# A change to a kernel

A Trainium2 kernel in raw Bass. Each change is traced through the code before it is run; then its result is given, and at the end why.

## The inputs

From the reference program:

~~~python
kernel_name = 'mk_adj_resnorm_d2_adj_r2_05a495'
~~~

The reference program's inputs, by name, type and shape:

~~~text
x: float32 [64, 128, 128]
adj: float32 [128, 128]
L0_gnn_Wg0: float32 [128, 128]
L0_gnn_bg0: float32 [128]
L0_gnn_Wg1: float32 [128, 128]
L0_gnn_bg1: float32 [128]
L0_gnn_Wih: float32 [4, 512, 128]
L0_gnn_Whh: float32 [4, 512, 128]
L0_gnn_bih: float32 [4, 512]
L0_gnn_bhh: float32 [4, 512]
L1_gnn_W1: float32 [256, 128]
L1_gnn_b1: float32 [256]
L1_gnn_g1: float32 [256]
L1_gnn_be1: float32 [256]
L1_gnn_W2: float32 [128, 256]
L1_gnn_b2: float32 [128]
L1_gnn_g2: float32 [128]
L1_gnn_be2: float32 [128]
~~~

## The kernel

This version passes the check below. Parts that the changes do not touch are left out, as marked.

~~~python
import concourse.bass as bass
from concourse import mybir
from concourse.alu_op_type import AluOpType as ALU
from contextlib import ExitStack
from dataclasses import dataclass
import math
F32 = mybir.dt.float32
F32R = mybir.dt.float32r
ACT = mybir.ActivationFunctionType
AX = mybir.AxisListType
B, T, D = 64, 128, 128
HID = 256
HALVES = HID // D
GATES = 4
I, F, G, O = range(GATES)
SKIPS = 4
NB = 4
COLS = NB * T
SLOTS = 2
CHUNKS = B // NB
EPS = 1e-5
FUNCS = {I: ACT.Sigmoid, F: ACT.Sigmoid, G: ACT.Tanh, O: ACT.Sigmoid}
ROW_BIH, ROW_BHH = 0, SKIPS * GATES
# ... lines 24 to 30 left out
NROWS = ROW_BE2 + 1
@dataclass(frozen=True)
class Windows:
    b0: int
# ... lines 35 to 38 left out
    def cols(self):
        return self.nb * self.nw
def chunk_pairs():
    half = B // 2
    p2 = [Windows(b0, half, w0, 16) for b0 in (0, half) for w0 in (0, 16)] + [Windows(0, B, w0, 8) for w0 in range(32, T // 2, 8)]
    p3 = [Windows(0, B, w0, 7) for w0 in range(0, 28, 7)] + [Windows(b0, half, 28, 14) for b0 in (0, half)]
    p4 = [Windows(b0, half, w0, 16) for b0 in (0, half) for w0 in (0, 16)]
    return [(p, chunks[n:n + SLOTS]) for p, chunks in ((2, p2), (3, p3), (4, p4)) for n in range(0, len(chunks), SLOTS)]
def gates_of(step):
    return [I, G, O] if step == 0 else [I, G, F, O]
PAIRS = chunk_pairs()
GATES_BEFORE = [sum(len(gates_of(s)) for q, _ in PAIRS[:n] for s in range(q)) for n in range(len(PAIRS) + 1)]
STEPS_BEFORE = [sum(q for q, _ in PAIRS[:n]) for n in range(len(PAIRS) + 1)]
CARRIES_BEFORE = [sum(q - 1 for q, _ in PAIRS[:n]) for n in range(len(PAIRS) + 1)]
def need(engine, counter, value):
    if value > 0:
        engine.wait_ge(counter, value)
def at_chunk(j, stage):
    c = j - stage
    return c if 0 <= c < CHUNKS else None
class Space:
    def __init__(self, nc, start, size):
        self.nc, self.at, self.end = nc, start, start + size
    def tile(self, name, shape, dt=F32):
        size = 4 * math.prod(shape[1:])
        got = self.nc.alloc_sbuf_tensor_at(name, shape, dt, offset=self.at)
        self.at += -(-size // 32) * 32
        assert self.at <= self.end, name
        return got
SB_START, SB_END = 16512, 229344
KB = 1024
def build(nc, x, adj, Wg0, bg0, Wg1, bg1, Wih, Whh, bih, bhh, W1, b1, g1, be1, W2, b2, g2, be2, out):
    x_v = x.rearrange("b t d -> t b d")
    out_v = out.rearrange("b t d -> t b d")
    with ExitStack() as kept:
        def sem(name):
            return kept.enter_context(nc.semaphore(name))
        bank = [kept.enter_context(nc.psum_tensor(f"bank{n}", [128, COLS], F32)) for n in range(8)]
        GNN, LSTM_A, LSTM_B = 55 * KB, 32 * KB, 36 * KB
        gnn_start = SB_END - GNN - LSTM_A - LSTM_B
        whole = Space(nc, SB_START, gnn_start - SB_START)
        gnn1 = Space(nc, gnn_start, GNN)
        gnn2 = Space(nc, gnn_start, GNN)
        work_a = Space(nc, gnn_start + GNN, LSTM_A)
        work_b = Space(nc, gnn_start + GNN + LSTM_A, LSTM_B)
        hid_space = Space(nc, gnn_start + GNN, LSTM_A + LSTM_B)
        H_hi = whole.tile("H_hi", [128, T, B], F32R)
        H_lo = whole.tile("H_lo", [128, T, B], F32R)
        ident = whole.tile("ident", [128, 128])
        a_hatT = whole.tile("a_hatT", [128, T])
        w1T = whole.tile("w1T", [128, HALVES, D])
        w2T = whole.tile("w2T", [128, HALVES, D])
        cols = whole.tile("cols", [128, NROWS])
        gate_bias = whole.tile("gate_bias", [128, SKIPS * GATES])
        adj_sb, adjT, a_norm, a_normT, a_diag, a_half = (
            gnn1.tile(n, [128, T]) for n in ("adj_sb", "adjT", "a_norm", "a_normT", "a_diag", "a_half"))
        degs = gnn1.tile("degs", [128, 8])
        wg0, wg1 = gnn1.tile("wg0", [128, D]), gnn1.tile("wg1", [128, D])
        bg1_row = gnn1.tile("bg1_row", [1, D])
        bg1_all = gnn1.tile("bg1_all", [128, 1, D])
        ones = gnn1.tile("ones", [128, 128])
        agg_bias = gnn1.tile("agg_bias", [128, 1, T])
        rows = gnn1.tile("rows", [NROWS, D])
        w1_nat, w2_nat = gnn1.tile("w1_nat", [128, HALVES, D]), gnn1.tile("w2_nat", [128, HALVES, D])
        GROUPS = [(0, 0)] + [(p, k) for p in range(1, SKIPS) for k in range(2)]
        w_nat = [gnn1.tile(f"w_nat{n}", [128, GATES, D]) for n in range(len(GROUPS))]
        xs = [gnn1.tile(f"xs{k}", [128, NB, D]) for k in range(SLOTS)]
        agg1 = gnn1.tile("agg1", [128, COLS])
        pre1, h1 = gnn1.tile("pre1", [128, NB, T]), gnn1.tile("h1", [128, NB, T])
        z2 = gnn1.tile("z2", [128, NB, D])
        h2_hi = [gnn1.tile(f"h2_hi{k}", [128, COLS], F32R) for k in range(SLOTS)]
        h2_lo = [gnn1.tile(f"h2_lo{k}", [128, COLS], F32R) for k in range(SLOTS)]
        P1_GATES = gates_of(0)
        NG = len(P1_GATES)
        p1_gate = {g: gnn1.tile(f"p1_gate{g}", [128, COLS]) for g in P1_GATES}
        p1_cell, p1_cell_tanh, p1_state = (gnn1.tile(n, [128, COLS]) for n in ("p1_cell", "p1_cell_tanh", "p1_state"))
        w_hi, w_lo = [[] for _ in range(SKIPS)], [[] for _ in range(SKIPS)]
        for n, (p, k) in enumerate(GROUPS):
            space = work_a if n < 3 else work_b
            w_hi[p].append(space.tile(f"w_hi{p}{k}", [128, GATES, D], F32R))
            w_lo[p].append(space.tile(f"w_lo{p}{k}", [128, GATES, D], F32R))
        gate, cell, cell_in, cell_tanh, state, state_hi, state_lo = [], [], [], [], [], [], []
        for x_, space in enumerate((work_a, work_b)):
            gate.append([space.tile(f"gate{x_}{g}", [128, COLS]) for g in range(GATES)])
            cell.append(space.tile(f"cell{x_}", [128, COLS]))
            cell_in.append(space.tile(f"cell_in{x_}", [128, COLS]))
            cell_tanh.append(space.tile(f"cell_tanh{x_}", [128, COLS]))
            state.append(space.tile(f"state{x_}", [128, COLS]))
            state_hi.append(space.tile(f"state_hi{x_}", [128, COLS], F32R))
            state_lo.append(space.tile(f"state_lo{x_}", [128, COLS], F32R))
        RING = 4
        x1 = gnn2.tile("x1", [128, B, D])
        h_sum = [gnn2.tile(f"h_sum{k}", [128, NB, T]) for k in range(SLOTS)]
        res = [gnn2.tile(f"res{k}", [128, NB, D]) for k in range(RING)]
        normed = [gnn2.tile(f"normed{k}", [128, NB, D]) for k in range(RING)]
        hid = [hid_space.tile(f"hid{n}", [128, B * T]) for n in range(HALVES)]
        o_all = hid[0]
        xr = [whole.tile(f"xr{k}", [128, NB, D]) for k in range(SLOTS)]
        hh = [whole.tile(f"hh{k}", [128, HALVES, COLS]) for k in range(SLOTS)]
        agg2 = [hh[k][:, 0, :] for k in range(SLOTS)]
        st = [whole.tile(f"st{k}", [128, NB, 6]) for k in range(RING)]
        mean_var = [whole.tile(f"mean_var{k}", [128, NB, 2]) for k in range(RING)]
        neg_mean, root, rstd, shift_row = (
            [whole.tile(f"{n}{k}", [128, NB, 1]) for k in range(RING)] for n in ("neg_mean", "root", "rstd", "shift_row"))
        mean = [mean_var[k][:, :, 0:1] for k in range(RING)]
        eps, warm = whole.tile("eps", [128, 1]), whole.tile("warm", [128, 1])
        minus_half = whole.tile("minus_half", [128, NB])
        early_var = [whole.tile(f"early_var{k}", [128, NB]) for k in range(RING)]
        bst = [whole.tile(f"bst{n}", [128, CHUNKS, 6]) for n in range(3)]
        bmv = whole.tile("bmv", [128, 3, 2])
        broot, brs, scale, mshift, shift = (whole.tile(n, [128, 3, 1]) for n in ("broot", "brs", "scale", "mshift", "shift"))
        adj_in, wg_in, small_in = sem("adj_in"), sem("wg_in"), sem("small_in")
        rows_by_act, rows_by_pool = sem("rows_by_act"), sem("rows_by_pool")
        w_in = [sem(f"w_in{n}") for n in range(len(GROUPS))]
        ident_zero, ident_made, ones_made = sem("ident_zero"), sem("ident_made"), sem("ones_made")
        prep_made, prep_hi, prep_lo = sem("prep_made"), sem("prep_hi"), sem("prep_lo")
        dve_prep, act_prep = sem("dve_prep"), sem("act_prep")
        bias_made, degs_root_out = sem("bias_made"), sem("degs_root_out")
        x_in = [sem(f"x_in{k}") for k in range(SLOTS)]
        agg1_made, agg1_out = sem("agg1_made"), sem("agg1_out")
        pre1_made, pre1_out, h1_out = sem("pre1_made"), sem("pre1_out"), sem("h1_out")
        z2_made, z2_out = sem("z2_made"), sem("z2_out")
        h2_made, h2_hi_out, h2_lo_out = sem("h2_made"), sem("h2_hi_out"), sem("h2_lo_out")
        p1_gates_made, p1_gates_out = sem("p1_gates_made"), sem("p1_gates_out")
        p1_cell_made, p1_tanh_out = sem("p1_cell_made"), sem("p1_tanh_out")
        p1_state_made, p1_hi_out, p1_out = sem("p1_state_made"), sem("p1_hi_out"), sem("p1_out")
        gates_made, gates_out, cell_made, tanh_out, state_made, state_hi_out, state_out, forgot, cell_in_made = (
            [sem(f"{n}{k}") for k in range(SLOTS)] for n in (
                "gates_made", "gates_out", "cell_made", "tanh_out", "state_made", "state_hi_out", "state_out", "forgot",
                "cell_in_made"))
        xr_in = [sem(f"xr_in{k}") for k in range(SLOTS)]
        stored = [sem(f"stored{k}") for k in range(RING)]
        centred = sem("centred")
        eps_made, bn_root, bn_step, bn1_done, bn2_done = (
            sem(n) for n in ("eps_made", "bn_root", "bn_step", "bn1_done", "bn2_done"))
        hsum_out, hT_made, res_out = sem("hsum_out"), sem("hT_made"), sem("res_out")
        half_made, early_var_out, early_rstd_out = sem("half_made"), sem("early_var_out"), sem("early_rstd_out")
        st_out, var_out, root_out, rstd_out, neg_out, shift_out, part_a, part_b = (
            sem(n) for n in ("st_out", "var_out", "root_out", "rstd_out", "neg_out", "shift_out", "part_a", "part_b"))
        agg2_made, agg2_out, hid_made, hid_out, bst_out = (
            sem(n) for n in ("agg2_made", "agg2_out", "hid_made", "hid_out", "bst_out"))
        hh_out, o_made, o_out, ost_out = sem("hh_out"), sem("o_made"), sem("o_out"), sem("ost_out")
        scaled_by_dve, scaled_by_pool, mix_made = sem("scaled_by_dve"), sem("scaled_by_pool"), sem("mix_made")
        AGG1, H1, Z2, H2, CELL = 0, 1, 2, 3, 5
        gate_bank = dict(zip(P1_GATES, bank))
        h2_bank, z2_bank, h1_bank, agg1_bank, spare = bank[NG:NG + 5]
        P_ADJ, P_BG1, P_ROWS, P_W, P_HAT, P_LSTM = 1, 2, 3, 4, 5, 6
        WEIGHTS_AT = {2: 0, 4: 1, 5: 2, 6: 3, 7: 4, 8: 5, 9: 6}
        def by_gate(ap):
            return ap.rearrange("p (g d) -> p g d", g=GATES)
        def load_lstm_weights(engine, n):
            p, k = GROUPS[n]
            engine.dma_start(w_nat[n][:, :, :], (Wih, Whh)[k][p].rearrange("(g h) d -> h g d", g=GATES)).then_inc(w_in[n], 16)
        VECTORS = ((ROW_BIH, bih.rearrange("p (g h) -> (p g) h", g=GATES), SKIPS * GATES),
                   (ROW_BHH, bhh.rearrange("p (g h) -> (p g) h", g=GATES), SKIPS * GATES),
                   *((row, v.rearrange("(n h) -> n h", n=size), size) for row, v, size in (
                       (ROW_B1, b1, HALVES), (ROW_G1, g1, HALVES), (ROW_BE1, be1, HALVES), (ROW_BG0, bg0, 1),
                       (ROW_B2, b2, 1), (ROW_G2, g2, 1), (ROW_BE2, be2, 1))))
        VECTORS_BY_ACT = 4
        def load_vector(engine, n, counter):
            row, v, size = VECTORS[n]
            engine.dma_start(rows[row:row + size, :], v).then_inc(counter, 16)
        def sp_gnn1(sp):
            def load_x(c):
                sp.dma_start(xs[c % SLOTS][:, :, :], x_v[:, c * NB:(c + 1) * NB, :]).then_inc(x_in[c % SLOTS], 16)
# ... lines 204 to 210 left out
            for c in range(SLOTS, CHUNKS):
                sp.wait_ge(agg1_made, c - SLOTS + 1)
                load_x(c)
        def pool_gnn1(pool):
            nc.gpsimd.memset(ident[:, :], 0.0).then_inc(ident_zero, 1)
            nc.gpsimd.memset(ones[:, :], 1.0).then_inc(ones_made, 1)
            pool.wait_ge(ident_zero, 1)
            nc.gpsimd.affine_select(out=ident[:, :], in_=ident[:, :], compare_op=ALU.not_equal, fill=1.0, base=0,
                                    pattern=[[-1, 128]], channel_multiplier=1).then_inc(ident_made, 1)
            for n in range(VECTORS_BY_ACT, len(VECTORS)):
                load_vector(pool, n, rows_by_pool)
            pool.dma_start(w1_nat[:, :, :], W1.rearrange("(n h) d -> h n d", n=HALVES)).then_inc(small_in, 16)
            pool.dma_start(w2_nat[:, :, :], W2.rearrange("o (n h) -> o n h", n=HALVES)).then_inc(small_in, 16)
            for n in range(1, len(GROUPS)):
                load_lstm_weights(pool, n)
        def pe_busy_small(count):
            for n in range(count):
                nc.tensor.matmul(spare[:, 0:128], ones[:, :], ones[:, :], start=True, stop=True)
        def pe_busy(target, count):
            for n in range(count):
                nc.tensor.matmul(target[:, :], ident[:, :], x1[:, 0:NB, :].rearrange("p b d -> p (b d)"), start=True, stop=True)
        def pe_gnn1(pe, before_last_cell):
            def weight_group(n):
                pe.wait_ge(w_in[n], 16)
                need(pe, prep_lo, n)
                for g in range(GATES):
                    last = nc.tensor.transpose(spare[:, g * D:(g + 1) * D], w_nat[n][:, g, :], ident[:, :])
                last.then_inc(prep_made, 1)
            def early(j):
                if j == 0:
                    pe.wait_ge(wg_in, 48)
                    pe.wait_ge(ones_made, 1)
                    pe.wait_ge(act_prep, 2)
                    nc.tensor.matmul(bank[0][:, 128:256], ones[0:1, :], bg1_row[:, :], start=True, stop=True).then_inc(prep_made, 1)
                    pe.wait_ge(rows_by_act, 16 * VECTORS_BY_ACT)
                    pe.wait_ge(rows_by_pool, 16 * (len(VECTORS) - VECTORS_BY_ACT))
                    nc.tensor.transpose(bank[1][:, 0:NROWS], rows[:, :], ident[0:NROWS, 0:NROWS])
                    nc.tensor.matmul(bank[1][:, 128:256], ones[:, :], adjT[:, :], start=True, stop=True).then_inc(prep_made, 1)
                if j == 1:
                    pe_busy_small(2)
                    pe.wait_ge(small_in, 32)
                    for n in range(HALVES):
                        nc.tensor.transpose(bank[2][:, n * D:(n + 1) * D], w1_nat[:, n, :], ident[:, :])
                    for n in range(HALVES):
                        last = nc.tensor.transpose(bank[2][:, (2 + n) * D:(3 + n) * D], w2_nat[:, n, :], ident[:, :])
                    last.then_inc(prep_made, 1)
                    pe.wait_ge(dve_prep, 7)
                    nc.tensor.transpose(bank[3][:, 0:T], a_half[:, :], ident[:, :]).then_inc(prep_made, 1)
                if j == 2:
                    pe.wait_ge(dve_prep, 9)
# ... lines 261 to 263 left out
            pe.wait_ge(adj_in, 16)
            pe.wait_ge(ident_made, 1)
            nc.tensor.transpose(bank[0][:, 0:T], adj_sb[:, :], ident[:, :])
            pe.wait_ge(dve_prep, 1)
            nc.tensor.transpose(bank[0][:, 256:384], a_norm[:, :], ident[:, :]).then_inc(prep_made, 1)
            pe_busy_small(2)
            pe.wait_ge(act_prep, 1)
            def iteration(j):
                c = at_chunk(j, CELL)
                if c is not None:
# ... lines 274 to 276 left out
                    for g in P1_GATES:
                        ps = gate_bank[g][:, :]
                        nc.tensor.matmul(ps, w_hi[0][0][:, g, :], h2_hi[k][:, :], start=True, stop=False)
                        nc.tensor.matmul(ps, w_hi[0][0][:, g, :], h2_lo[k][:, :], start=False, stop=False)
                        nc.tensor.matmul(ps, w_lo[0][0][:, g, :], h2_hi[k][:, :], start=False, stop=True).then_inc(p1_gates_made, 1)
                c = at_chunk(j, H2)
                if c is not None:
                    pe.wait_ge(z2_out, c + 1)
                    need(pe, h2_lo_out, c)
                    for b in range(NB):
                        last = nc.tensor.matmul(h2_bank[:, b * T:(b + 1) * T], z2[:, b, :], adjT[:, :], start=True, stop=True)
                    last.then_inc(h2_made, 1)
                c = at_chunk(j, Z2)
                if c is not None:
                    pe.wait_ge(h1_out, c + 1)
                    for b in range(NB):
                        last = nc.tensor.matmul(z2_bank[:, b * D:(b + 1) * D], h1[:, b, :], wg1[:, :], start=True, stop=True)
                    last.then_inc(z2_made, 1)
                c = at_chunk(j, H1)
                if c is not None:
                    pe.wait_ge(agg1_out, c + 1)
                    nc.tensor.matmul(h1_bank[:, :], wg0[:, :], agg1[:, :], start=True, stop=True).then_inc(pre1_made, 1)
                c = at_chunk(j, AGG1)
                if c is not None:
                    k = c % SLOTS
                    pe.wait_ge(x_in[k], 16 * (c // SLOTS + 1))
                    for b in range(NB):
                        last = nc.tensor.matmul(agg1_bank[:, b * T:(b + 1) * T], xs[k][:, b, :], adjT[:, :], start=True, stop=True)
                    last.then_inc(agg1_made, 1)
                early(j)
# ... lines 307 to 312 left out
        def act_gnn1(act):
            for n in range(VECTORS_BY_ACT):
                load_vector(act, n, rows_by_act)
            def weight_group(n):
                p, k = GROUPS[n]
                act.wait_ge(prep_made, P_LSTM + n)
                nc.scalar.copy(w_hi[p][k][:, :, :], by_gate(spare[:, :])).then_inc(prep_hi, 1)
            def early(j):
                if j == 0:
                    act.wait_ge(prep_made, P_BG1)
                    nc.scalar.copy(bg1_all[:, 0, :], bank[0][:, 128:256]).then_inc(act_prep, 1)
                    act.wait_ge(dve_prep, 5)
                    nc.scalar.activation(degs[:, 6:7], degs[:, 4:5], ACT.Sqrt).then_inc(degs_root_out, 1)
                if j == 1:
                    act.wait_ge(prep_made, P_W)
                    nc.scalar.copy(w1T[:, :, :], bank[2][:, 0:2 * D].rearrange("p (n d) -> p n d", n=HALVES))
                    nc.scalar.copy(w2T[:, :, :], bank[2][:, 2 * D:4 * D].rearrange("p (n d) -> p n d", n=HALVES)).then_inc(act_prep, 1)
            act.wait_ge(prep_made, P_ADJ)
            nc.scalar.copy(adjT[:, :], bank[0][:, 0:T]).then_inc(act_prep, 1)
            nc.scalar.copy(a_normT[:, :], bank[0][:, 256:384]).then_inc(act_prep, 1)
            def iteration(j):
                lstm = at_chunk(j, CELL)
                if lstm is not None:
                    need(act, p1_state_made, lstm)
                    for k, g in enumerate(P1_GATES):
                        act.wait_ge(p1_gates_made, lstm * NG + (k + 1))
                        nc.scalar.activation(p1_gate[g][:, :], gate_bank[g][:, :], FUNCS[g],
# ... lines 340 to 360 left out
        def dve_gnn1(dve):
            done = [0]
            def step(ins):
                done[0] += 1
                ins.then_inc(dve_prep, 1)
                dve.wait_ge(dve_prep, done[0])
            def weight_group(n):
                p, k = GROUPS[n]
                dve.wait_ge(prep_hi, n + 1)
                nc.vector.tensor_tensor(w_lo[p][k][:, :, :], by_gate(spare[:, :]), w_hi[p][k][:, :, :].bitcast(F32),
                                        ALU.subtract).then_inc(prep_lo, 1)
            def early(j):
                if j == 0:
# ... lines 374 to 385 left out
            dve.wait_ge(adj_in, 16)
            dve.wait_ge(ident_made, 1)
            step(nc.vector.tensor_tensor(a_norm[:, :], adj_sb[:, :], ident[:, :], ALU.add))
            step(nc.vector.tensor_tensor(a_diag[:, :], a_norm[:, :], ident[:, :], ALU.mult))
# ... lines 390 to 395 left out
            def iteration(j):
# ... lines 397 to 412 left out
                if c is not None:
                    k = c % SLOTS
                    dve.wait_ge(h2_hi_out, c + 1)
                    nc.vector.scalar_tensor_tensor(out=h2_lo[k][:, :], in0=h2_bank[:, :], scalar=0.0, in1=h2_hi[k][:, :].bitcast(F32),
                                                   op0=ALU.max, op1=ALU.subtract).then_inc(h2_lo_out, 1)
                if lstm is not None:
                    dve.wait_ge(p1_gates_out, lstm * NG + 3)
# ... lines 420 to 423 left out
                    dve.wait_ge(p1_state_made, lstm + 1)
                    nc.vector.tensor_copy(H_hi[:, :, here], by_time).then_inc(p1_hi_out, 1)
                    dve.wait_ge(p1_hi_out, lstm + 1)
                    nc.vector.tensor_tensor(H_lo[:, :, here], by_time, H_hi[:, :, here].bitcast(F32), ALU.subtract).then_inc(p1_out, 1)
                early(j)
                if j in WEIGHTS_AT:
# ... lines 430 to 432 left out
        def gate_bank_of(x, g):
            return bank[(SLOTS - 1 - x) * GATES + g]
        def positions(buf, p, ch, step):
            by_window = buf[:, 0:T // p * p, :].rearrange("d (w s) b -> d w s b", s=p)
            return by_window[:, ch.w0:ch.w0 + ch.nw, step, ch.b0:ch.b0 + ch.nb]
        WRITTEN_BY = {4: ((1, 1), (1, 1)), 5: ((2, 2), (2, 2)), 6: ((3, 3), (3, 3)), 7: ((5, 5), (6, 5)), 8: ((5, 5), (6, 6))}
        def wait_inputs(pe, q, x):
            p, chunks = PAIRS[q]
            if p == 2:
                pe.wait_ge(p1_out, (chunks[x].b0 + chunks[x].nb) // NB)
            else:
                for y in range(SLOTS):
                    pe.wait_ge(state_out[y], STEPS_BEFORE[WRITTEN_BY[q][x][y] + 1])
        def gate_no(q, step, k):
            return GATES_BEFORE[q] + sum(len(gates_of(s)) for s in range(step)) + k
        EARLY = 4
        LAST = len(PAIRS) - 1
        def early_chunk(q, step, x):
            return SLOTS * (step - 1) + x if q == LAST and 0 < step <= EARLY // SLOTS else None
        def pe_early_turn(pe, q, step, x):
            c = early_chunk(q, step, x)
            pe.wait_ge(gates_out[x], gate_no(q, step, 0) + 1)
            pe.wait_ge(hsum_out, c + 1)
            for b in range(NB):
                last = nc.tensor.transpose(gate_bank_of(x, I)[:, b * D:(b + 1) * D], h_sum[c % SLOTS][:, b, :], ident[:, :])
            last.then_inc(hT_made, 1)
        def pe_inputs(pe, q, step, x):
            p, chunks = PAIRS[q]
# ... lines 461 to 465 left out
            for g in gates:
                ps = gate_bank_of(x, g)[:, 0:ch.cols]
                if g in before:
                    pe.wait_ge(gates_out[x], first - len(before) + before.index(g) + 1)
                if g == I and early_chunk(q, step - 1, x) is not None:
                    pe.wait_ge(res_out, early_chunk(q, step - 1, x) + 1)
                nc.tensor.matmul(ps, w_hi[p - 1][0][:, g, :], in_hi, start=True, stop=False)
                nc.tensor.matmul(ps, w_hi[p - 1][0][:, g, :], in_lo, start=False, stop=False)
                last = nc.tensor.matmul(ps, w_lo[p - 1][0][:, g, :], in_hi, start=False, stop=step == 0)
                if step == 0:
                    last.then_inc(gates_made[x], 1)
        def pe_states(pe, q, step, x):
            p, chunks = PAIRS[q]
            n = chunks[x].cols
            pe.wait_ge(state_out[x], STEPS_BEFORE[q] + step)
            for g in gates_of(step):
                ps = gate_bank_of(x, g)[:, 0:n]
                nc.tensor.matmul(ps, w_hi[p - 1][1][:, g, :], state_hi[x][:, 0:n], start=False, stop=False)
                nc.tensor.matmul(ps, w_hi[p - 1][1][:, g, :], state_lo[x][:, 0:n], start=False, stop=False)
                nc.tensor.matmul(ps, w_lo[p - 1][1][:, g, :], state_hi[x][:, 0:n],
                                 start=False, stop=True).then_inc(gates_made[x], 1)
        def pe_first_inputs(pe):
            pe.wait_ge(p1_out, CHUNKS // 2)
            pe.wait_ge(prep_lo, len(GROUPS))
            pe.wait_ge(agg1_out, CHUNKS)
            pe.wait_ge(pre1_out, CHUNKS)
            pe.wait_ge(z2_out, CHUNKS)
            pe_inputs(pe, 0, 0, 0)
        def pe_lstms(pe):
            for q, (p, chunks) in enumerate(PAIRS):
                for step in range(p):
                    for x in range(SLOTS):
# ... lines 498 to 510 left out
        def act_lstms(act, after_step, before_last_tanh):
            for q, (p, chunks) in enumerate(PAIRS):
                def gate_functions(x, step, which):
                    n = chunks[x].cols
                    for k in which:
                        g = gates_of(step)[k]
                        j = (p - 1) * GATES + g
                        act.wait_ge(gates_made[x], gate_no(q, step, k) + 1)
                        nc.scalar.activation(gate[x][g][:, 0:n], gate_bank_of(x, g)[:, 0:n], FUNCS[g],
                                             bias=gate_bias[:, j:j + 1]).then_inc(gates_out[x], 1)
                def tanh_of_cell(x, step):
                    n = chunks[x].cols
                    act.wait_ge(cell_made[x], STEPS_BEFORE[q] + step + 1)
                    nc.scalar.activation(cell_tanh[x][:, 0:n], cell[x][:, 0:n], ACT.Tanh).then_inc(tanh_out[x], 1)
                for step in range(p):
                    for x in range(SLOTS):
# ... lines 527 to 529 left out
                        if x > 0:
                            tanh_of_cell(x - 1, step)
                        gate_functions(x, step, range(2, len(gates_of(step))))
                    if q == LAST and step == p - 1:
                        before_last_tanh()
# ... lines 535 to 537 left out
        def dve_lstms(dve, early_res, early_stats, before_last_state):
            for q, (p, chunks) in enumerate(PAIRS):
                def cell_input(x, step):
                    n = chunks[x].cols
                    dve.wait_ge(gates_out[x], gate_no(q, step, 1) + 1)
                    target, counter = (cell[x], cell_made[x]) if step == 0 else (cell_in[x], cell_in_made[x])
                    nc.vector.tensor_tensor(target[:, 0:n], gate[x][I][:, 0:n], gate[x][G][:, 0:n], ALU.mult).then_inc(counter, 1)
                def cell_update(x, step):
                    n = chunks[x].cols
                    carried = CARRIES_BEFORE[q] + step
                    dve.wait_ge(gates_out[x], gate_no(q, step, 2) + 1)
                    nc.vector.tensor_tensor(cell[x][:, 0:n], gate[x][F][:, 0:n], cell[x][:, 0:n], ALU.mult).then_inc(forgot[x], 1)
                    dve.wait_ge(forgot[x], carried)
                    dve.wait_ge(cell_in_made[x], carried)
                    nc.vector.tensor_tensor(cell[x][:, 0:n], cell[x][:, 0:n], cell_in[x][:, 0:n], ALU.add).then_inc(cell_made[x], 1)
                def new_state(x, step):
                    n = chunks[x].cols
                    dve.wait_ge(gates_out[x], gate_no(q, step, len(gates_of(step)) - 1) + 1)
                    dve.wait_ge(tanh_out[x], STEPS_BEFORE[q] + step + 1)
                    nc.vector.tensor_tensor(state[x][:, 0:n], gate[x][O][:, 0:n], cell_tanh[x][:, 0:n],
                                            ALU.mult).then_inc(state_made[x], 1)
                def split_state(x, step):
                    ch = chunks[x]
                    n = ch.cols
                    if step == p - 1:
                        to_hi, to_lo = positions(H_hi, p, ch, step), positions(H_lo, p, ch, step)
                        whole_state = state[x][:, 0:n].rearrange("p (w b) -> p w b", b=ch.nb)
                    else:
                        to_hi, to_lo, whole_state = state_hi[x][:, 0:n], state_lo[x][:, 0:n], state[x][:, 0:n]
                    dve.wait_ge(state_made[x], STEPS_BEFORE[q] + step + 1)
                    nc.vector.tensor_copy(to_hi, whole_state).then_inc(state_hi_out[x], 1)
                    dve.wait_ge(state_hi_out[x], STEPS_BEFORE[q] + step + 1)
                    nc.vector.tensor_tensor(to_lo, whole_state, to_hi.bitcast(F32), ALU.subtract).then_inc(state_out[x], 1)
                for step in range(p):
                    for x in range(SLOTS):
# ... lines 573 to 579 left out
                        if x > 0:
                            split_state(x - 1, step)
                    if q == LAST and step == p - 1:
                        before_last_state()
                    new_state(SLOTS - 1, step)
                    split_state(SLOTS - 1, step)
                    for x in range(SLOTS):
                        if early_chunk(q, step, x) is not None:
                            early_stats(early_chunk(q, step, x))
        def wait_final_states(engine, c):
            for q, (p, chunks) in enumerate(PAIRS):
                for y, ch in enumerate(chunks):
                    if p == SKIPS and ch.b0 <= c * NB < ch.b0 + ch.nb:
                        engine.wait_ge(state_out[y], STEPS_BEFORE[q + 1])
        TURN, LN, LN_END, AGG2, HIDDEN, STATS = 0, 1, 2, 3, 5, 7
        MIX, START, END_DVE, END_ACT = range(4)
        POOL1 = slice(3, NB)
        BY_ACT = range(0, 3)
        SCALED_BY_DVE = 2
        hT_bank, agg2_bank, o_bank = bank[4:6], bank[6:8], bank[4:6]
        hid_bank = [bank[0:2], bank[2:4]]
        AHEAD = 4
        mix_bank = bank
        def end_by_act(c):
            return 2 if c >= CHUNKS - 2 else 3 + c % 2
        def parts_by_dve(c):
            return sum(end_by_act(n) < NB for n in range(c + 1))
        def wait_ended(engine, c):
            engine.wait_ge(part_a, CHUNKS + c + 1)
            engine.wait_ge(part_b, CHUNKS + parts_by_dve(c))
        def columns(c):
            return slice(c * COLS, (c + 1) * COLS)
        def batches_of(c):
            return slice(c * NB, (c + 1) * NB)
        def ln_stats(st_of, rows_of):
            for b in range(NB):
                last = nc.vector.bn_stats(st_of[:, b, :], rows_of(b))
            last.then_inc(st_out, 1)
        def ln_aggr(dve, n, k):
            dve.wait_ge(st_out, n + 1)
            for b in range(NB):
                last = nc.vector.bn_aggr(mean_var[k][:, b, :], st[k][:, b, :])
            last.then_inc(var_out, 1)
        def ln_root(act, n, k):
            act.wait_ge(var_out, n + 1)
            nc.scalar.activation(root[k][:, :, 0], mean_var[k][:, :, 1], ACT.Sqrt, bias=eps[:, 0:1]).then_inc(root_out, 1)
        def ln_rstd(dve, n, k):
            dve.wait_ge(root_out, n + 1 - EARLY)
            nc.vector.reciprocal(rstd[k][:, :, 0], root[k][:, :, 0]).then_inc(rstd_out, 1)
        def early_rstd(pool, n, k):
            pool.wait_ge(var_out, n + 1)
            nc.gpsimd.tensor_scalar(early_var[k][:, :], mean_var[k][:, :, 1], EPS, None, ALU.add).then_inc(early_var_out, 1)
            pool.wait_ge(early_var_out, n + 1)
            nc.gpsimd.tensor_tensor(rstd[k][:, :, 0], early_var[k][:, :], minus_half[:, :], ALU.pow).then_inc(early_rstd_out, 1)
        def ln_shift(pool, n, k):
            pool.wait_ge(var_out, n + 1)
            nc.gpsimd.tensor_scalar(neg_mean[k][:, :, 0], mean_var[k][:, :, 0], -1.0, None, ALU.mult).then_inc(neg_out, 1)
            pool.wait_ge(neg_out, n + 1)
            if n < EARLY:
                pool.wait_ge(early_rstd_out, n + 1)
            else:
                pool.wait_ge(rstd_out, n + 1 - EARLY)
            nc.gpsimd.tensor_tensor(shift_row[k][:, :, 0], neg_mean[k][:, :, 0], rstd[k][:, :, 0], ALU.mult).then_inc(shift_out, 1)
        def scale_outputs(engine, c, counter):
            here = o_all[:, columns(c)]
            engine.tensor_scalar(here, here, scale[:, 2, :], shift[:, 2, :], ALU.mult, ALU.add).then_inc(counter, 1)
        def ln_by_act(act, n, k, rows_of, target_of, batches):
            act.wait_ge(shift_out, n + 1)
            for b in batches:
                last = nc.scalar.activation(target_of(b), rows_of(b), ACT.Identity, bias=shift_row[k][:, b, :],
                                            scale=rstd[k][:, b, :])
            last.then_inc(part_a, 1)
        def mix_rows(c):
            return lambda b: mix_bank[c % len(bank)][:, b * D:(b + 1) * D]
        def batch_norm(dve, count, which, gain, bias, done):
            lo, hi = which[0], which[-1] + 1
            for n in which:
                last = nc.vector.bn_aggr(bmv[:, n, :], bst[n][:, :, :].rearrange("p c s -> p (c s)"))
            last.then_inc(bn_step, 1)
            dve.wait_ge(bn_root, count // 4 + 1)
            nc.vector.reciprocal(brs[:, lo:hi, 0], broot[:, lo:hi, 0]).then_inc(bn_step, 1)
            dve.wait_ge(bn_step, count + 2)
            nc.vector.tensor_tensor(scale[:, lo:hi, 0], brs[:, lo:hi, 0], gain, ALU.mult).then_inc(bn_step, 1)
            dve.wait_ge(bn_step, count + 3)
            nc.vector.tensor_tensor(mshift[:, lo:hi, 0], bmv[:, lo:hi, 0], scale[:, lo:hi, 0], ALU.mult).then_inc(bn_step, 1)
            dve.wait_ge(bn_step, count + 4)
            nc.vector.tensor_tensor(shift[:, lo:hi, 0], bias, mshift[:, lo:hi, 0], ALU.subtract).then_inc(done, 1)
        def sp_gnn2(sp):
            for c in range(CHUNKS):
                need(sp, res_out, c - SLOTS + 1)
                sp.dma_start(xr[c % SLOTS][:, :, :], x_v[:, batches_of(c), :]).then_inc(xr_in[c % SLOTS], 16)
            for c in range(CHUNKS):
                wait_ended(sp, c)
                sp.dma_start(out_v[:, batches_of(c), :], normed[c % RING][:, :, :]).then_inc(stored[c % RING], 16)
            for k in range(RING):
                sp.wait_ge(stored[k], 16 * (CHUNKS // RING))
        def pool_gnn2(pool):
            nc.gpsimd.memset(eps[:, :], EPS).then_inc(eps_made, 1)
            nc.gpsimd.memset(minus_half[:, :], -0.5).then_inc(half_made, 1)
            pool.wait_ge(half_made, 1)
            def sum_of_halves(c):
                k = c % SLOTS
                wait_final_states(pool, c)
                need(pool, hT_made, c + 1 - SLOTS)
                nc.gpsimd.tensor_tensor(h_sum[k][:, :, :].rearrange("p b t -> p t b"), H_hi[:, :, batches_of(c)].bitcast(F32),
                                        H_lo[:, :, batches_of(c)].bitcast(F32), ALU.add).then_inc(hsum_out, 1)
            def normalise(c):
                k = c % RING
                ln_shift(pool, c, k)
                mine = x1[:, c * NB + POOL1.start:c * NB + POOL1.stop, :]
                shape = [128, POOL1.stop - POOL1.start, D]
                nc.gpsimd.tensor_tensor(mine, res[k][:, POOL1, :], mean[k][:, POOL1, :].to_broadcast(shape),
                                        ALU.subtract).then_inc(centred, 1)
                pool.wait_ge(centred, c + 1)
                nc.gpsimd.tensor_tensor(mine, mine, rstd[k][:, POOL1, :].to_broadcast(shape), ALU.mult).then_inc(part_b, 1)
            def third_pass(j):
                if j + SCALED_BY_DVE < CHUNKS:
                    scale_outputs(nc.gpsimd, j + SCALED_BY_DVE, scaled_by_pool)
                c = at_chunk(j, END_DVE)
                if c is not None:
                    ln_shift(pool, CHUNKS + c, c % RING)
            for c in range(EARLY):
                sum_of_halves(c)
            for c in range(EARLY):
                if c == EARLY // 2:
                    for ahead in range(SLOTS):
                        sum_of_halves(EARLY + ahead)
                early_rstd(pool, c, c % RING)
                normalise(c)
            for j in range(EARLY + LN_END, CHUNKS + LN_END):
                if j < CHUNKS:
                    sum_of_halves(j)
                normalise(j - LN_END)
            pool.wait_ge(bn2_done, 1)
            for j in range(CHUNKS + END_DVE):
                third_pass(j)
        def pe_gnn2(pe):
            def first_pass(j):
                c = at_chunk(j, HIDDEN)
                if c is not None:
                    k = c % SLOTS
                    pe.wait_ge(agg2_out, c + 1)
                    need(pe, hid_out, c + 1 - SLOTS)
                    if c == 0:
                        pe.wait_ge(gates_out[1], GATES_BEFORE[-1])
                    for h in range(HALVES):
                        last = nc.tensor.matmul(hid_bank[k][h][:, :], w1T[:, h, :], agg2[k], start=True, stop=True)
                    last.then_inc(hid_made, 1)
                c = at_chunk(j, TURN)
                if c is not None:
                    k = c % SLOTS
                    pe.wait_ge(hsum_out, c + 1)
                    need(pe, res_out, c + 1 - SLOTS)
                    for b in range(NB):
                        last = nc.tensor.transpose(hT_bank[k][:, b * D:(b + 1) * D], h_sum[k][:, b, :], ident[:, :])
                    last.then_inc(hT_made, 1)
                aggregate(j - AGG2)
            def aggregate(c):
                if c < CHUNKS:
                    k = c % SLOTS
                    pe.wait_ge(part_a, c + 1)
                    pe.wait_ge(part_b, c + 1)
                    need(pe, agg2_out, c + 1 - SLOTS)
                    for b in range(NB):
                        last = nc.tensor.matmul(agg2_bank[k][:, b * T:(b + 1) * T], x1[:, c * NB + b, :], a_hatT[:, :], start=True, stop=True)
                    last.then_inc(agg2_made, 1)
            def second_pass(c):
                k = c % SLOTS
                need(pe, o_out, c + 1 - SLOTS)
                for h in range(HALVES):
                    pe.wait_ge(hh_out, c * HALVES + h + 1)
                    last = nc.tensor.matmul(o_bank[k][:, :], w2T[:, h, :], hh[k][:, h, :], start=h == 0, stop=h == HALVES - 1)
                last.then_inc(o_made, 1)
            def kept_rows(c):
                nc.tensor.matmul(mix_bank[c % len(bank)][:, :], ident[:, :], x1[:, batches_of(c), :].rearrange("p b d -> p (b d)"),
                                 start=True, stop=False)
            def third_pass(c):
                if c < SCALED_BY_DVE:
                    pe.wait_ge(scaled_by_dve, c + 1)
                else:
                    pe.wait_ge(scaled_by_pool, c + 1 - SCALED_BY_DVE)
                for b in range(NB):
                    last = nc.tensor.matmul(mix_rows(c)(b), o_all[:, c * COLS + b * T:c * COLS + (b + 1) * T], ident[:, :],
                                            start=False, stop=b == NB - 1)
                last.then_inc(mix_made, 1)
            pe.wait_ge(gates_out[0], GATES_BEFORE[-1])
            for c in range(EARLY - AGG2):
                aggregate(c)
            for j in range(EARLY, CHUNKS + HIDDEN):
                first_pass(j)
            pe_busy(agg2_bank[0], 6)
            for c in range(CHUNKS):
                second_pass(c)
            for c in range(AHEAD):
                kept_rows(c)
            for c in range(CHUNKS):
                third_pass(c)
                if c + AHEAD < CHUNKS:
                    if c + AHEAD >= len(bank):
                        wait_ended(pe, c + AHEAD - len(bank))
                    kept_rows(c + AHEAD)
        def act_ln_end(act, c):
            k = c % RING
            ln_by_act(act, c, k, lambda b: res[k][:, b, :], lambda b: x1[:, c * NB + b, :], BY_ACT)
        def act_aggregated(act, c):
            k = c % SLOTS
            act.wait_ge(agg2_made, c + 1)
            nc.scalar.copy(agg2[k], agg2_bank[k][:, :]).then_inc(agg2_out, 1)
        def act_gnn2(act):
            act.wait_ge(eps_made, 1)
            nc.scalar.activation(warm[:, :], eps[:, :], ACT.Sqrt)
            def first_pass(j):
                c = at_chunk(j, HIDDEN)
                if c is not None:
                    k = c % SLOTS
                    act.wait_ge(hid_made, c + 1)
# ... lines 796 to 811 left out
            def second_pass(c):
                k = c % SLOTS
                need(act, o_made, c + 1 - SLOTS)
                for h in range(HALVES):
                    nc.scalar.activation(hh[k][:, h, :], hid[h][:, columns(c)],
                                         ACT.Relu, bias=shift[:, h, :], scale=scale[:, h, :]).then_inc(hh_out, 1)
            def third_pass(j):
                c = at_chunk(j, END_ACT)
                if c is not None:
                    ring = c % RING
                    if end_by_act(c) < NB:
                        act.wait_ge(part_b, CHUNKS + parts_by_dve(c))
                    else:
                        need(act, stored[ring], 16 * (c // RING))
                    ln_by_act(act, CHUNKS + c, ring, mix_rows(c), lambda b: normed[ring][:, b, :], range(end_by_act(c)))
                c = at_chunk(j, START)
                if c is not None:
                    ln_root(act, CHUNKS + c, c % RING)
# ... lines 830 to 832 left out
            nc.scalar.activation(broot[:, 0:2, 0], bmv[:, 0:2, 1], ACT.Sqrt, bias=eps[:, 0:1]).then_inc(bn_root, 1)
            act.wait_ge(bn1_done, 1)
            for c in range(CHUNKS):
                second_pass(c)
# ... lines 837 to 840 left out
        def dve_residual(dve, c, turned):
            k = c % RING
            dve.wait_ge(hT_made, c + 1)
            dve.wait_ge(xr_in[c % SLOTS], 16 * (c // SLOTS + 1))
            need(dve, part_a, c + 1 - RING)
            need(dve, part_b, c + 1 - RING)
            nc.vector.tensor_tensor(res[k][:, :, :], turned[:, :].rearrange("p (b d) -> p b d", b=NB),
                                    xr[c % SLOTS][:, :, :], ALU.add).then_inc(res_out, 1)
        def dve_residual_stats(dve, c):
            k = c % RING
            dve.wait_ge(res_out, c + 1)
            ln_stats(st[k], lambda b: res[k][:, b, :])
        def dve_first_pass(dve, j):
            start, end, stats = at_chunk(j, LN), at_chunk(j, LN_END), at_chunk(j, STATS)
            def hidden_stats(h):
                if stats is not None:
                    ins = nc.vector.bn_stats(bst[h][:, stats, :], hid[h][:, columns(stats)])
                    if h == HALVES - 1:
                        ins.then_inc(bst_out, 1)
# ... lines 860 to 870 left out
        def dve_gnn2(dve, begun):
            def second_pass(c):
                k = c % SLOTS
                dve.wait_ge(o_made, c + 1)
                nc.vector.tensor_scalar(o_all[:, columns(c)], o_bank[k][:, :], cols[:, ROW_B2:ROW_B2 + 1], None, ALU.add).then_inc(o_out, 1)
                dve.wait_ge(o_out, c + 1)
                nc.vector.bn_stats(bst[2][:, c, :], o_all[:, columns(c)]).then_inc(ost_out, 1)
            def third_pass(j):
                start, end = at_chunk(j, START), at_chunk(j, END_DVE)
                if start is not None:
                    k = start % RING
                    dve.wait_ge(mix_made, start + 1)
                    ln_stats(st[k], mix_rows(start))
                if end is not None:
                    ln_rstd(dve, CHUNKS + end, end % RING)
                if start is not None:
                    ln_aggr(dve, CHUNKS + start, start % RING)
                if end is not None and end_by_act(end) < NB:
                    e = end % RING
                    need(dve, stored[e], 16 * (end // RING))
                    dve.wait_ge(rstd_out, CHUNKS + end + 1 - EARLY)
                    for b in range(end_by_act(end), NB):
                        last = nc.vector.tensor_scalar(normed[e][:, b, :], mix_rows(end)(b), mean[e][:, b, 0:1], rstd[e][:, b, 0:1],
                                                       ALU.subtract, ALU.mult)
                    last.then_inc(part_b, 1)
            for j in range(begun, CHUNKS + STATS):
                dve_first_pass(dve, j)
            dve.wait_ge(bst_out, CHUNKS)
            batch_norm(dve, 0, [0, 1], cols[:, ROW_G1:ROW_G1 + 2], cols[:, ROW_BE1:ROW_BE1 + 2], bn1_done)
            for c in range(CHUNKS):
                second_pass(c)
# ... lines 902 to 908 left out
        with nc.Block() as block:
            @block.sync
            def _(sp):
                sp_gnn1(sp)
                sp_gnn2(sp)
            @block.gpsimd
            def _(pool):
                pool_gnn1(pool)
                pool_gnn2(pool)
            @block.tensor
            def _(pe):
                pe_gnn1(pe, before_last_cell=lambda: pe_first_inputs(pe))
                pe_lstms(pe)
                pe_gnn2(pe)
            @block.scalar
            def _(act):
                act_gnn1(act)
                def early_normalise(step):
                    if step == EARLY // SLOTS:
                        for c in range(EARLY // 2):
                            act_ln_end(act, c)
                act_lstms(act, after_step=early_normalise, before_last_tanh=lambda: act_aggregated(act, 0))
                act_gnn2(act)
            @block.vector
            def _(dve):
                def early_stats(c):
                    dve_residual_stats(dve, c)
                    ln_aggr(dve, c, c % RING)
                dve_gnn1(dve)
                dve_lstms(dve, early_res=lambda c, turned: dve_residual(dve, c, turned), early_stats=early_stats,
                          before_last_state=lambda: dve_first_pass(dve, EARLY + LN))
                dve_gnn2(dve, EARLY + LN + 1)
_INS = ["x", "adj", "L0_gnn_Wg0", "L0_gnn_bg0", "L0_gnn_Wg1", "L0_gnn_bg1", "L0_gnn_Wih", "L0_gnn_Whh", "L0_gnn_bih",
        "L0_gnn_bhh", "L1_gnn_W1", "L1_gnn_b1", "L1_gnn_g1", "L1_gnn_be1", "L1_gnn_W2", "L1_gnn_b2", "L1_gnn_g2",
        "L1_gnn_be2"]
def kernel(**inputs):
# ... lines 945 to 950 left out
    for name in _INS:
        a = _np.ascontiguousarray(inputs[name])
        arrays[f"in_{name}_dram"] = a
        args.append(nc.dram_tensor(f"in_{name}_dram", a.shape, _mybir.dt.from_np(a.dtype), kind="ExternalInput").ap())
    args.append(nc.dram_tensor("out_dram", (B, T, D), _mybir.dt.float32, kind="ExternalOutput").ap())
# ... lines 956 to 959 left out
~~~

## The check

Each version is built for the chip and then run in the instruction-level simulator with its race detector on. The run must end, and the outputs must be finite and agree with the reference within bounds. A version can fail by a data race, a semaphore race, a deadlock, NaN or inf, wrong values, a read of memory that it has not written, or a refusal by the build. The simulator fills memory that was never written with NaN and refuses most reads of bytes that still belong to an earlier tile.

## Change 1, to the kernel above

~~~diff
--- before.py
+++ after.py
@@ -84,7 +84,11 @@
         hid_space = Space(nc, gnn_start + GNN, LSTM_A + LSTM_B)
         H_hi = whole.tile("H_hi", [128, T, B], F32R)
         H_lo = whole.tile("H_lo", [128, T, B], F32R)
+        x1_parts = Space(nc, SB_START, 64 * KB)
+        x1_hi = x1_parts.tile("x1_hi", [128, B, D], F32R)
+        x1_lo = x1_parts.tile("x1_lo", [128, B, D], F32R)
         ident = whole.tile("ident", [128, 128])
+        ident_r = whole.tile("ident_r", [128, 128], F32R)
         a_hatT = whole.tile("a_hatT", [128, T])
         w1T = whole.tile("w1T", [128, HALVES, D])
         w2T = whole.tile("w2T", [128, HALVES, D])
@@ -171,6 +175,7 @@
         centred = sem("centred")
         eps_made, bn_root, bn_step, bn1_done, bn2_done = (
             sem(n) for n in ("eps_made", "bn_root", "bn_step", "bn1_done", "bn2_done"))
+        ident_r_made, x1_hi_out, x1_lo_out = sem("ident_r_made"), sem("x1_hi_out"), sem("x1_lo_out")
         hsum_out, hT_made, res_out = sem("hsum_out"), sem("hT_made"), sem("res_out")
         half_made, early_var_out, early_rstd_out = sem("half_made"), sem("early_var_out"), sem("early_rstd_out")
         st_out, var_out, root_out, rstd_out, neg_out, shift_out, part_a, part_b = (
@@ -598,7 +603,8 @@
         SCALED_BY_DVE = 2
         hT_bank, agg2_bank, o_bank = bank[4:6], bank[6:8], bank[4:6]
         hid_bank = [bank[0:2], bank[2:4]]
-        AHEAD = 4
+        AHEAD, LATE_BANK = 6, 4
+        SPLIT_FIRST = 2
         mix_bank = bank
         def end_by_act(c):
             return 2 if c >= CHUNKS - 2 else 3 + c % 2
@@ -675,6 +681,8 @@
                 sp.wait_ge(stored[k], 16 * (CHUNKS // RING))
         def pool_gnn2(pool):
             nc.gpsimd.memset(eps[:, :], EPS).then_inc(eps_made, 1)
+            pool.wait_ge(ident_made, 1)
+            nc.gpsimd.tensor_copy(ident_r[:, :], ident[:, :]).then_inc(ident_r_made, 1)
             nc.gpsimd.memset(minus_half[:, :], -0.5).then_inc(half_made, 1)
             pool.wait_ge(half_made, 1)
             def sum_of_halves(c):
@@ -692,6 +700,13 @@
                                         ALU.subtract).then_inc(centred, 1)
                 pool.wait_ge(centred, c + 1)
                 nc.gpsimd.tensor_tensor(mine, mine, rstd[k][:, POOL1, :].to_broadcast(shape), ALU.mult).then_inc(part_b, 1)
+            def split_kept(c):
+                here = batches_of(c)
+                pool.wait_ge(part_a, c + 1)
+                nc.gpsimd.tensor_copy(x1_hi[:, here, :], x1[:, here, :]).then_inc(x1_hi_out, 1)
+                pool.wait_ge(x1_hi_out, c + 1)
+                nc.gpsimd.tensor_tensor(x1_lo[:, here, :], x1[:, here, :], x1_hi[:, here, :].bitcast(F32),
+                                        ALU.subtract).then_inc(x1_lo_out, 1)
             def third_pass(j):
                 if j + SCALED_BY_DVE < CHUNKS:
                     scale_outputs(nc.gpsimd, j + SCALED_BY_DVE, scaled_by_pool)
@@ -710,6 +725,12 @@
                 if j < CHUNKS:
                     sum_of_halves(j)
                 normalise(j - LN_END)
+            pool.wait_ge(hT_made, CHUNKS)
+            for c in range(SPLIT_FIRST):
+                split_kept(c)
+            pool.wait_ge(bn1_done, 1)
+            for c in range(SPLIT_FIRST, CHUNKS):
+                split_kept(c)
             pool.wait_ge(bn2_done, 1)
             for j in range(CHUNKS + END_DVE):
                 third_pass(j)
@@ -751,8 +772,10 @@
                     last = nc.tensor.matmul(o_bank[k][:, :], w2T[:, h, :], hh[k][:, h, :], start=h == 0, stop=h == HALVES - 1)
                 last.then_inc(o_made, 1)
             def kept_rows(c):
-                nc.tensor.matmul(mix_bank[c % len(bank)][:, :], ident[:, :], x1[:, batches_of(c), :].rearrange("p b d -> p (b d)"),
-                                 start=True, stop=False)
+                pe.wait_ge(x1_lo_out, c + 1)
+                for n, part in enumerate((x1_hi, x1_lo)):
+                    nc.tensor.matmul(mix_bank[c % len(bank)][:, :], ident_r[:, :],
+                                     part[:, batches_of(c), :].rearrange("p b d -> p (b d)"), start=n == 0, stop=False)
             def third_pass(c):
                 if c < SCALED_BY_DVE:
                     pe.wait_ge(scaled_by_dve, c + 1)
@@ -770,7 +793,11 @@
             pe_busy(agg2_bank[0], 6)
             for c in range(CHUNKS):
                 second_pass(c)
+            pe.wait_ge(ident_r_made, 1)
             for c in range(AHEAD):
+                if c == LATE_BANK:
+                    pe_busy(mix_bank[len(bank) - 1], 2)
+                    pe.wait_ge(o_out, CHUNKS)
                 kept_rows(c)
             for c in range(CHUNKS):
                 third_pass(c)
~~~

### Trace

1. The hunks in order.
   - `x1_parts` is a second `Space` at `SB_START` of 64 KB, holding `x1_hi` and `x1_lo` (F32R) over the bytes of `H_hi` and `H_lo`. `ident_r` is a new 512-byte tile in `whole`.
   - New semaphores: `ident_r_made`, `x1_hi_out`, `x1_lo_out`.
   - `AHEAD` goes from 4 to 6; `LATE_BANK` 4 and `SPLIT_FIRST` 2 are new.
   - Pool: `ident_r` copy, the `split_kept` function, and its calls after the normalise loop.
   - PE: `kept_rows` becomes two F32R matmuls behind a wait on `x1_lo_out`.
   - PE: a wait on `ident_r_made`; before chunk 4 two busy matmuls into bank 7 and a wait on `o_out`.

2. Space. `H_hi` is 128*64*4 = 32768 bytes, and so is `x1_hi`, so the pair fills 65536 exactly and covers H only. `whole` has 86880 bytes (gnn_start = 229344 - 125952 = 103392).
   - H 65536; ident, ident_r and a_hatT 1536; w1T and w2T 2048; cols about 192 (the row lines are partly left out, but the vectors give 42 rows); gate_bias 64: 69376.
   - xr 4096, hh 8192: 81664.
   - st 384, mean_var 128, the four LN columns 512, eps and warm 64, minus_half 32, early_var 128: 82912.
   - bst 1152, bmv 32, five more 160: 84256.

   About 2600 bytes remain. Semaphores come to about 100, below the 256 on the core, of which some are reserved.

3. Does the pool overwrite H while someone still uses it? `split_kept(0)` follows `pool.wait_ge(hT_made, CHUNKS)`. `hT_made` comes from `pe_early_turn` for chunks 0..3 and from TURN in `first_pass` for 4..15: 16 in all, so the wait means the turn of chunk 15 completed. That turn waited for `hsum_out` 16, so every pool read of H is complete. Those sums waited in `wait_final_states` for the last `state_out` of both p=4 pairs, so DVE's final writes and residual reads of H are complete. PE's LSTM reads of H precede the turn of chunk 15 on PE, and the Trainium skill's TensorE page has matmuls start and complete in program order. No later printed line reads H.

4. Is x1 finished when it is split? ACT writes batches 0..2 of a chunk and increments `part_a`; the pool writes batch 3 and increments `part_b`. `split_kept(c)` waits on `part_a` only. Does anything order the pool's own write before its read? The Trainium skill warns that pool instructions are no barrier between cores, and this kernel waits on such pairs, for example `centred`. For c = 0 and 1: at j = 15 the turn of chunk 15 comes after j = 14's `aggregate(11)`, which waited `part_b` 12. So `hT_made` 16 carries `part_b` >= 12. For c = 2..15 the pool waits for `bn1_done`; it follows `bst_out` 16, which needs all hidden chunks, hence `agg2_out` 16 and, through `aggregate(15)`, `part_b` 16. The missing wait is supplied transitively in both groups.

5. Inside the split: the copy increments `x1_hi_out`, the pool waits for c+1, then subtracts into `x1_lo` and increments `x1_lo_out`. PE's wait for `x1_lo_out` c+1 therefore covers both parts of chunk c. Each chunk owns its own 2 KB, and each semaphore has one incrementing engine.

6. Operand rules. All pool operands are SBUF. `x1_hi` and `x1_lo` are written as F32R and the subtraction reads the high part through `bitcast(F32)`. Stationary `ident_r` and moving `part` are both F32R, with 4*128 = 512 columns, one bank. `ident_r` is written on pool after `pool.wait_ge(ident_made, 1)`, and PE waits `ident_r_made` 1. Does a group that begins in F32R and ends in fp32 accumulate? `start=n == 0` clears the bits once; the low part and the four third-pass matmuls carry `start=False` and add. If pool's F32R output rounds like DVE's, hi plus lo restores x1 to nearly fp32. The Trainium skill does not say how pool rounds to F32R; this stays a small uncertainty over values.

7. Banks. Chunks 0..3 take banks 0..3, the hid banks: PE has passed `hh_out` for every chunk, which lies behind `bn1_done` and so behind the statistics of all hid. Chunks 4 and 5 take banks 4 and 5, the `o_bank` pair that DVE reads in `second_pass`. `pe.wait_ge(o_out, CHUNKS)` sits before chunk 4, and `o_out` is incremented by the very instruction that reads the bank, 16 times. The busy matmuls hit bank 7, `agg2_bank[1]`; its last ACT copy is covered by `agg2_out` 16, which PE met before hidden chunk 15. They precede kept_rows(7) on PE. Banks 6 and 7 get kept rows after third_pass 0 and 1.

8. Does the deeper lead deadlock? After `third_pass(2)`, c+AHEAD = 8, so PE waits `wait_ended(0)`: `part_a` 17 and `part_b` 17. DVE at j = 2 first needs `mix_made` 3, already issued by `third_pass(2)`; it then does `ln_rstd(0)`, aggregates and writes batch 3. Pool at j = 2 scales chunk 4 and makes the shift. ACT reaches END_ACT of chunk 0 at j = 3, before it starts chunk 3; its j = 2 needs only DVE's j = 2. A middle trip c = 6 waits `wait_ended(4)` and DVE j = 6 has `mix_made` 7; ring slot 0 needs the store of chunk 0, which SP issues once chunk 0 ended. The last, c = 9, waits `wait_ended(7)` with `mix_made` 10 done. AHEAD 6 sits exactly at the bound and still closes.

9. Earlier cycles: the pool's wait on `hT_made` comes after all its normalises and `bn1_done` needs nothing later from pool. `kept_rows` waits on splits which precede pool's `bn2_done` wait, and DVE's second pass needs only PE's second pass. `eps_made` still comes first in `pool_gnn2`. No cycle appears.

10. The riskiest access is the write of `x1_hi`/`x1_lo` over H together with the read of pool's own x1 batch; it is closed by `pool.wait_ge(hT_made, CHUNKS)` and `pool.wait_ge(bn1_done, 1)`. The tight AHEAD also closes. Only F32R rounding on pool and the omitted lines leave doubt, so a pass is the forecast.

Verdict before the run: it passes the check (chance of passing: 84 in 100).

### Result

The version passed the check. It also gave the right result on a Trainium2 chip.

## Why change 1 passed

A near version failed with a data race:

~~~text
RaceCondition: Single-core race (core 0)
READ(ident_53) without proper synchronization with prior op WRITE(ident_53) which is Pool instruction #8, but this READ is only synchronized with Pool instructions through #5.
Prior Instruction I-315 :  PL TensorScalarAffineSelect out=[dt.float32@ident_53_set:[[128, 128], [1, 128]]] in=[R[Pool_val_1065353216_316], dt.float32@ident_53_set:[[128, 128], [1, 128]]] base=0 pattern=[[-1, 128]] channel_multiplier=1 compare_op=AluOpType.not_equal fill_value=nan  update:S[ident_made]++1
[cut]
~~~

From that version to this one:

~~~diff
--- before.py
+++ after.py
@@ -682,4 +682,5 @@
         def pool_gnn2(pool):
             nc.gpsimd.memset(eps[:, :], EPS).then_inc(eps_made, 1)
+            pool.wait_ge(ident_made, 1)
             nc.gpsimd.tensor_copy(ident_r[:, :], ident[:, :]).then_inc(ident_r_made, 1)
             nc.gpsimd.memset(minus_half[:, :], -0.5).then_inc(half_made, 1)
~~~

The added `nc.gpsimd.tensor_copy(ident_r[:, :], ident[:, :])` reads what `affine_select` wrote into `ident` earlier on the same engine. `pool.wait_ge(ident_made, 1)` directly before the copy keeps it right, because `affine_select` itself carries `.then_inc(ident_made, 1)`.

The near version lacks only this wait. Its message names READ(ident_53) against the earlier write by `TensorScalarAffineSelect`, Pool instruction #8, with the read synchronized only through #5. The reading instruction is not printed; it is likely this copy, the read that the differing line guards. Queue order and the `memset` of `eps` between do not count as order. In the present version no other line supplies it: `ident_zero` covers only the first memset, and `half_made` is waited on after the copy.

The deciding rule, from the message, is that a Pool read of an earlier Pool write needs a wait that covers that write or an explicit drain; the wait may be on its own semaphore or, as for batch 3 of `x1` in step 4, on one that follows it through another engine. The Trainium skill's GPSIMD page supports a narrower rule: a wait is needed where a core reads partitions that a different core wrote. Here both operands start at partition 0 and span 128 partitions, so each core rereads its own 16. By that page the near version's fault may not appear on silicon; its chip run is not run. The present version was right on the chip.

The trace in hindsight. Step 6 decided it, closing the `ident` read with `pool.wait_ge(ident_made, 1)`; step 10 ranked other accesses as riskier.

Step 8 is false in two places. "first needs `mix_made` 3": `START` is 1, so DVE at j = 2 starts chunk 1 and needs 2. ("before it starts chunk 3" holds but is loose: ACT at j = 3 ends chunk 0 and then starts chunk 2.) "exactly at the bound": after `third_pass(c)` `mix_made` is c + 1, while ending chunk c - 2 needs only c, so one increment is spare. Step 10 repeats this error when it calls `AHEAD` tight. The no-deadlock conclusion stands.

Step 7's clearing of banks 0 to 3 rests partly on left-out lines of `first_pass`. The pass settles step 6's doubt about F32R rounding on Pool within the check's bounds, and the chip result was right too.

To carry over. When a change adds a Pool instruction that reads a tile an earlier Pool instruction wrote, check for a wait that covers that write or an explicit drain before the read; the wait may be on its own semaphore or come through another engine that waited on it, and the race detector does not take Pool queue order as enough.
